# A change to a kernel

A Trainium2 kernel in raw Bass. Each change is traced through the code before it is run; then its result is given, and at the end why.

## The inputs

From the reference program:

~~~python
kernel_name = 'mk_decoder_postln_d1_seqx_r8_4ee709'
~~~

The reference program's inputs, by name, type and shape:

~~~text
x: float32 [2, 256, 128]
ctx_1024: float32 [2, 512, 128]
L0_attn_router_w: float32 [1, 128]
L0_attn_router_b: float32 [1]
L0_attn_wq: float32 [256, 128]
L0_attn_wk: float32 [256, 128]
L0_attn_wv: float32 [256, 128]
L0_xattn_Wq: float32 [16, 128, 8]
L0_xattn_bq: float32 [16, 8]
L0_xattn_Wk: float32 [16, 128, 8]
L0_xattn_bk: float32 [16, 8]
L0_xattn_Wv: float32 [16, 128, 8]
L0_xattn_bv: float32 [16, 8]
L0_xattn_Wo: float32 [128, 128]
L0_xattn_bo: float32 [128]
L0_ffn_Wg_s: float32 [256, 128]
L0_ffn_Wu_s: float32 [256, 128]
L0_ffn_Wd_s: float32 [128, 256]
L0_ffn_Wg: float32 [8, 256, 128]
L0_ffn_Wu: float32 [8, 256, 128]
L0_ffn_Wd: float32 [8, 128, 256]
L0_ffn_Wr: float32 [8, 128]
L0_ffn_rb: float32 [8]
~~~

## The kernel

This version passes the check below. Parts that the changes do not touch are left out, as marked.

~~~python
import numpy as np
import concourse.bass as bass
from concourse import mybir
from contextlib import ExitStack
F32 = mybir.dt.float32
BF16 = mybir.dt.bfloat16
F32R = mybir.dt.float32r
ALU = mybir.AluOpType
ACT = mybir.ActivationFunctionType
AX = mybir.AxisListType
P = 128
B, T, S, D = 2, 256, 512, 128
H, DH = 16, 8
INNER, EXPERTS = 256, 8
FFNS = EXPERTS + 1
TT, SC, IC = T // P, S // P, INNER // P
KEEP = T // 2
EPS = 1e-5
SCALE = 1.0 / float(np.sqrt(DH))
BF16_ONES = float(np.array([0x3F803F80], np.uint32).view(np.float32)[0])
Q_PART = [0, 0, 0, 1, 1, 2]
K_PART = [0, 1, 2, 0, 1, 0]
# ... lines 23 to 54 stand in the diff
        def sb(name, shape, dt=F32):
            return ctx.enter_context(nc.sbuf_tensor(name, shape, dt))
        def sem(name):
            return ctx.enter_context(nc.semaphore(name))
        x_sb = sb("x_sb", [P, B * TT, D])
# ... lines 60 to 62 left out
        ctx_sb = sb("ctx_sb", [P, B * S])
        wqb_sb, wkb_sb = sb("wqb_sb", [P, P + 1]), sb("wkb_sb", [P, P + 1])
        wq_sb, bq_sb, wk_sb, bk_sb = wqb_sb[:, 0:P], wqb_sb[:, P:P + 1], wkb_sb[:, 0:P], wkb_sb[:, P:P + 1]
        wv_sb = sb("wv_sb", [P, H * DH])
# ... lines 67 to 70 left out
        wg_sb = sb("wg_sb", [P, FFNS, INNER])
        wu_sb = sb("wu_sb", [P, FFNS, INNER])
        wd_sb = sb("wd_sb", [P, FFNS, IC, D])
        wg_hi, wg_lo, wu_hi, wu_lo = (sb(n, [P, FFNS, INNER], F32R) for n in ("wg_hi", "wg_lo", "wu_hi", "wu_lo"))
        ident = sb("ident", [P, P])
        ident_b = sb("ident_b", [P, P], BF16)
        earlier = sb("earlier", [P, TT, T])
        earlier8 = sb("earlier8", [P, TT, EXPERTS, EXPERTS])
        all_one = sb("all_one", [P, T])
        pick = sb("pick", [P, 2, 2, P])
# ... lines 81 to 84 left out
        rw_wide = sb("rw_wide", [P, B * TT, P])
# ... lines 86 to 89 left out
        pre_ln = sb("pre_ln", [P, B * TT, D])
        x1 = sb("x1", [P, B * TT, D])
        x1_bo = sb("x1_bo", [P, B * TT, D])
        x1t = sb("x1t", [P, B, T])
        k_part = sb("k_part", [P, B, 3, S], BF16)
        k_rest = sb("k_rest", [P, B, S])
        q_part = sb("q_part", [P, B, 3, T], BF16)
        q_rest = sb("q_rest", [P, B, T])
        k_pack = sb("k_pack", [PACK, B, H, S], BF16)
        q_pack = sb("q_pack", [PACK, B, H, T], BF16)
        v_aug = sb("v_aug", [P, B, SC, H, 32])
        neg_max = sb("neg_max", [P, B * GROUPS, TT, GROUPS])
        max_rest = sb("max_rest", [P, TT, GROUPS])
        max_part = sb("max_part", [P, 2, TT, 3, GROUPS], BF16)
        max_t = sb("max_t", [3 * GROUPS, 2, T], BF16)
        probs = sb("probs", [P, 3, GROUPS, T])
        junk = probs[:, :, :, :].rearrange("p s j t -> p (s j) t")
        o_sb = sb("o_sb", [P, 2, T])
        inv_den = sb("inv_den", [P, T])
        ht = sb("ht", [P, T])
        x2 = sb("x2", [P, B * TT, D])
        x2t = sb("x2t", [P, B, T])
        x2t_hi, x2t_lo = sb("x2t_hi", [P, B, T], F32R), sb("x2t_lo", [P, B, T], F32R)
        logits = sb("logits", [P, TT, EXPERTS])
# ... lines 114 to 121 left out
        silu = sb("silu", [P, 2, IC * T])
        scaled = sb("scaled", [P, 2, TT * D])
        hidden = sb("hidden", [P, 2, IC, T])
        out_sb = x1
        ring = [ctx.enter_context(nc.psum_tensor(f"ring{i}", [P, 2, 512], F32)) for i in range(2)]
        e_bank = [ctx.enter_context(nc.psum_tensor(f"e_bank{i}", [P, 512], F32)) for i in range(2)]
        o_bank, y_bank = (ctx.enter_context(nc.psum_tensor(n, [P, 512], F32)) for n in ("o_bank", "y_bank"))
        g_bank, u_bank = ring[1][:, 0, :], ring[1][:, 1, :]
        ld = {n: sem("ld_" + n) for n in ("row", "x0", "x1", "flip0", "flip1", "ctx0", "ctx1", "wk", "wv", "wq", "wo",
                                          "bias", "wg", "wu", "wd")}
        consts = sem("consts")
        pads = sem("pads")
        v_blank = sem("v_blank")
# ... lines 135 to 140 stand in the diff
        v_ready = sem("v_ready")
# ... lines 142 to 148 stand in the diff
        w_hi, w_lo = sem("w_hi"), sem("w_lo")
        g_full, u_full, y_full = sem("g_full"), sem("u_full"), sem("y_full")
        silu_done, hidden_ready, y_free = (sem(n) for n in ("silu_done", "hidden_ready", "y_free"))
# ... lines 152 to 159 stand in the diff
        @block.sync
        def _(sp):
            def load(name, dst, src):
                sp.dma_start(dst, src).then_inc(ld[name], 16)
            load("row", row_sb[:, :], row_router.to_broadcast([P, D + 1]))
# ... lines 165 to 169 left out
            def pack_k(b):
                for n, part in sorted(enumerate(K_PART), key=lambda x: x[1]):
                    sp.wait_ge((k1_ready, k2_ready, k3_ready)[part], b + 1)
                    if n == 0:
                        sp.wait_ge(pads, 2 * b + 1)
                    sp.dma_start(k_pack[DH * n:DH * (n + 1), b, :, :], k_part[:, b, part, :]).then_inc(packed[b], 16)
            def pack_q(b):
                for n, part in enumerate(Q_PART):
                    sp.wait_ge((q1_ready, q2_ready, q3_ready)[part], b + 1)
                    if n == 0:
                        sp.wait_ge(q0_pad if b == 0 else pads, 1 if b == 0 else 2)
                    sp.dma_start(q_pack[DH * n:DH * (n + 1), b, :, :], q_part[:, b, part, :]).then_inc(packed[b], 16)
            pack_k(0)
            pack_q(0)
            load("wg", wg_sb[:, :, :], w_gate)
# ... lines 185 to 191 stand in the diff
                    pack_k(1)
                if g == 1:
                    pack_q(1)
                if g == 2:
                    load("wd", wd_sb[:, :, :, :], w_down)
            out_v = out.rearrange("b (t p) d -> p (b t) d", p=P)
            for b in range(B):
                sp.wait_ge(out_ready, b + 1)
                sp.dma_start(out_v[:, TT * b:TT * b + TT, :], out_sb[:, TT * b:TT * b + TT, :]).then_inc(stored, 16)
            sp.wait_ge(stored, 16 * B)
        @block.gpsimd
        def _(pool):
            steps = [0]
            def link(ins):
                steps[0] += 1
                ins.then_inc(pool_step, 1)
                pool.wait_ge(pool_step, steps[0])
            nc.gpsimd.memset(ident[:, :], 0.0)
            nc.gpsimd.memset(earlier[:, :, :], 1.0)
            link(nc.gpsimd.memset(neg_half[:, :], -0.5))
            nc.gpsimd.affine_select(out=ident[:, :], in_=ident[:, :], compare_op=ALU.not_equal, fill=1.0, base=0,
                                    pattern=[[-1, P]], channel_multiplier=1).then_inc(consts, 1)
            nc.gpsimd.affine_select(out=earlier[:, :, :], in_=earlier[:, :, :], compare_op=ALU.is_gt, fill=0.0,
                                    base=0, pattern=[[P, TT], [-1, T]], channel_multiplier=1).then_inc(consts, 1)
            pool.wait_ge(consts, 2)
            nc.gpsimd.memset(k_pack[:, 0, :, :].rearrange("p h s -> p (h s)").bitcast(F32), BF16_ONES).then_inc(pads, 1)
            def power(k, lo, n=TT):
                pool.wait_ge(var_ready, k + 1)
                nc.gpsimd.tensor_tensor(rstd[:, lo:lo + n], var_eps[:, lo:lo + n], neg_half[:, 0:n],
                                        ALU.pow).then_inc(rstd_ready, 1)
            nc.gpsimd.memset(q_pack[:, 1, :, :].rearrange("p h s -> p (h s)").bitcast(F32), 0.0).then_inc(pads, 1)
            power(0, 0)
            nc.gpsimd.tensor_copy(ident_b[:, :], ident[:, :]).then_inc(consts, 1)
            link(nc.gpsimd.memset(v_aug[:, :, :, :, :], 0.0))
            v_heads = v_aug[:, :, :, :, :].rearrange("p b c (h a) w -> p (b c h) a w", a=2)
            for a in range(2):
                nc.gpsimd.memset(v_heads[:, :, a, 16 + DH * a:16 + DH * (a + 1)], 1.0).then_inc(v_blank, 1)
# ... lines 229 to 232 left out
            link(nc.gpsimd.memset(pick[:, :, :, :], 0.0))
            for part in range(2):
                for pair in range(2):
                    v = pick[:, part, pair, :].rearrange("p (j c) -> p j c", j=4)[:, :, 16 * pair:16 * pair + 16]
                    nc.gpsimd.affine_select(out=v, in_=v, compare_op=ALU.not_equal, fill=1.0, base=-16 * part,
# ... lines 238 to 242 left out
            for b in range(B):
                pool.wait_ge(x1_ready, b + 1)
                for t in range(TT * b, TT * b + TT):
                    last = nc.gpsimd.tensor_tensor(x1_bo[:, t, :], x1[:, t, :], bo_sb, ALU.add)
                last.then_inc(x1_bo_ready, 1)
            def split_weights(k):
                pool.wait_ge(w_hi, k + 1)
                w, hi, lo = ((wg_sb, wg_hi, wg_lo), (wu_sb, wu_hi, wu_lo))[k % 2]
                e = slice(3 * (k // 2), 3 * (k // 2) + 3)
                nc.gpsimd.tensor_tensor(lo[:, e, :], w[:, e, :], hi[:, e, :].bitcast(F32), ALU.subtract).then_inc(w_lo, 1)
            def max_parts(g):
# ... lines 254 to 267 stand in the diff
                if g < 3:
                    split_weights(2 * g)
                    split_weights(2 * g + 1)
                if g == 6:
                    power(2, 0)
            for t in range(TT):
# ... lines 274 to 283 stand in the diff
                m = f - b
                pool.wait_ge(scaled_ready, m + 1)
                if m:
# ... lines 287 to 292 stand in the diff
                act.dma_start(dst, src).then_inc(ld[name], 16)
            load("ctx0", ctx_sb[:, 0:S], ctx_t[:, 0:S])
            load("wk", wkb_sb[:, :], wk_bk)
            load("ctx1", ctx_sb[:, S:2 * S], ctx_t[:, S:2 * S])
            load("wv", wv_sb[:, :], wv)
# ... lines 298 to 301 left out
            def k1_of(b):
                act.wait_ge(k_full, b + 1)
                nc.scalar.activation(k_part[:, b, 0, :], (g_bank, u_bank)[b][:, 0:S], ACT.Identity,
                                     bias=bk_sb).then_inc(k1_ready, 1)
            def k2_of(b):
# ... lines 307 to 317 stand in the diff
            k2_of(0)
            q1_of(0)
            q2_of(0)
            k2_of(1)
            def scale_rows(f):
                b, e = divmod(f, FFNS)
                if e == FFNS - 1:
# ... lines 325 to 329 left out
                if e == 0:
                    nc.scalar.copy(scaled[:, m % 2, :], y_bank[:, 0:TT * D]).then_inc(scaled_ready, 1)
                else:
                    if e == 1:
                        act.wait_ge(weights_ready, b + 1)
                    for t in range(TT):
                        last = nc.scalar.activation(scaled[:, m % 2, D * t:D * t + D], y_bank[:, D * t:D * t + D],
                                                    ACT.Copy, scale=weight[:, b, t, e - 1:e])
                    last.then_inc(scaled_ready, 1)
            for n in range(STEPS):
                v = n - PV_LAG - 1
                if 0 <= v < UNITS and v % 8 == 7:
                    act.wait_ge(pv_done, v + 1)
                    nc.scalar.copy(o_sb[:, v // 8 % 2, :], o_bank[:, 0:T]).then_inc(o_moved, 1)
                u = n - E_LAG
                if 0 <= u < UNITS:
                    if u >= 3:
                        act.wait_ge(pv_done, u - 2)
                    for half in range(2):
                        act.wait_ge(e_full, 2 * u + half + 1)
                        nc.scalar.activation(probs[:, u % 3, 2 * half:2 * half + 2, :],
                                             e_bank[half][:, :].rearrange("p (j t) -> p j t", j=2), ACT.Exp,
                                             scale=SCALE).then_inc(exp_done, 1)
# ... lines 353 to 364 stand in the diff
                    e = slice(3 * (k // 2), 3 * (k // 2) + 3)
                    if k < 2:
                        act.wait_ge(ld[name], 16)
                    nc.scalar.copy(hi[:, e, :], w[:, e, :]).then_inc(w_hi, 1)
                if n in EXPERT_AT:
                    f = EXPERT_AT[n]
# ... lines 371 to 375 left out
        def _(dve):
            steps = [0]
            def link(ins):
                steps[0] += 1
                ins.then_inc(dve_step, 1)
# ... lines 381 to 389 stand in the diff
                link(last)
                for t in range(lo, lo + TT):
                    last = nc.vector.bn_aggr(moments[:, t, :], stats[:, t, :])
                link(last)
                nc.vector.tensor_scalar(var_eps[:, lo:lo + TT], moments[:, lo:lo + TT, 1], EPS, None,
                                        ALU.add).then_inc(var_ready, 1)
            def normalize(dst, src, lo, k, signal, value):
                dve.wait_ge(rstd_ready, k + 1)
                for t in range(lo, lo + TT):
                    last = nc.vector.tensor_scalar(dst[:, t, :], src[:, t, :], moments[:, t, 0:1], rstd[:, t:t + 1],
                                                   ALU.subtract, ALU.mult)
                last.then_inc(signal, 1)
            nc.vector.memset(warm[:, :], 0.0).then_inc(ready_to_warm, 1)
            nc.vector.memset(all_one[:, :], 1.0)
            nc.vector.memset(q_pack[:, 0, :, :].rearrange("p h s -> p (h s)").bitcast(F32), 0.0).then_inc(q0_pad, 1)
            def row_weights(b):
                dve.wait_ge(ld[f"x{b}"], 16)
                lo = TT * b
                if b == 0:
                    dve.wait_ge(ld["row"], 16)
                for t in range(lo, lo + TT):
                    last = nc.vector.tensor_tensor_reduce(junk[:, t, 0:D], x_sb[:, t, :], rw_w, 1.0, 0.0, ALU.mult,
                                                          ALU.add, rw_dot[:, t:t + 1])
                link(last)
                link(nc.vector.tensor_scalar(rw[:, lo:lo + TT], rw_dot[:, lo:lo + TT], rw_b, None, ALU.add))
                for t in range(lo, lo + TT):
                    last = nc.vector.tensor_scalar(rw_wide[:, t, :], all_one[:, 0:P], rw[:, t:t + 1], None, ALU.mult)
                last.then_inc(rw_ready, 1)
            def k_rest_of(b):
                dve.wait_ge(k1_ready, b + 1)
                nc.vector.scalar_tensor_tensor(out=k_rest[:, b, :], in0=(g_bank, u_bank)[b][:, 0:S], scalar=bk_sb,
                                               in1=k_part[:, b, 0, :], op0=ALU.add,
                                               op1=ALU.subtract).then_inc(k_rest_ready, 1)
            def k3_of(b):
                dve.wait_ge(k2_ready, b + 1)
# ... lines 425 to 435 stand in the diff
                                        ALU.subtract).then_inc(q3_ready, 1)
            def v_of(b):
                dve.wait_ge(v_full, b + 1)
# ... lines 439 to 445 stand in the diff
                    last = nc.vector.tensor_tensor(dst[:, :, :, a, DH * a:DH * (a + 1)], src[:, :, :, a, :],
                                                   bias[:, :, a, :].unsqueeze(1).to_broadcast([P, SC, H // 2, DH]), ALU.add)
                last.then_inc(v_ready, 1)
            def rank_rows(b):
                lo = TT * b
# ... lines 451 to 457 stand in the diff
                                                   accum_out=above[:, lo + t:lo + t + 1])
                    last = nc.vector.scalar_tensor_tensor(out=junk[:, 2 * (lo + t) + 1, :], in0=rows, scalar=rw[:, lo + t:lo + t + 1],
                                                          in1=earlier[:, t, :], op0=ALU.is_equal, op1=ALU.mult,
                                                          accum_out=ties[:, lo + t:lo + t + 1])
                link(last)
                link(nc.vector.tensor_tensor(rank[:, lo:lo + TT], above[:, lo:lo + TT], ties[:, lo:lo + TT], ALU.add))
                link(nc.vector.tensor_scalar(kept[:, lo:lo + TT], rank[:, lo:lo + TT], KEEP - 0.5, None, ALU.is_lt))
            def residual_1(b):
                dve.wait_ge(ld[f"flip{b}"], 16)
                for t in range(TT * b, TT * b + TT):
                    last = nc.vector.scalar_tensor_tensor(out=pre_ln[:, t, :], in0=flip_sb[:, t, :], scalar=kept[:, t:t + 1],
# ... lines 469 to 476 stand in the diff
            moments_of(pre_ln, 0, 0)
            k_rest_of(0)
            normalize(x1, pre_ln, 0, 0, x1_ready, 1)
            k3_of(0)
            copy_x1t(0)
            row_weights(1)
            k_rest_of(1)
            q_rest_of(0)
            q3_of(0)
            rank_rows(1)
            residual_1(1)
            moments_of(pre_ln, TT, 1)
# ... lines 489 to 520 stand in the diff
                link(nc.vector.tensor_scalar(e_one[:, :, :], e_neg[:, :, :], 1.0, None, ALU.add))
                link(nc.vector.reciprocal(prob[:, :, :], e_one[:, :, :]))
                rival = prob[:, :, :].unsqueeze(2).to_broadcast(shape)
                own = prob[:, :, :].unsqueeze(3).to_broadcast(shape)
                nc.vector.tensor_tensor(beat[:, :, :, :], rival, own, ALU.is_gt)
                link(nc.vector.tensor_tensor(tie8[:, :, :, :], rival, own, ALU.is_equal))
                if b == 0:
                    dve.wait_ge(consts, 8)
                link(nc.vector.tensor_tensor(tie8[:, :, :, :], tie8[:, :, :, :], earlier8[:, :, :, :], ALU.mult))
                link(nc.vector.tensor_tensor(beat[:, :, :, :], beat[:, :, :, :], tie8[:, :, :, :], ALU.add))
                link(nc.vector.tensor_reduce(rank8[:, :, :], beat[:, :, :, :], AX.X, ALU.add))
                link(nc.vector.tensor_scalar(top2[:, :, :], rank8[:, :, :], 1.5, None, ALU.is_lt))
                nc.vector.tensor_tensor(weight[:, b, :, :], prob[:, :, :], top2[:, :, :], ALU.mult).then_inc(weights_ready, 1)
            def finish(b):
                f = FFNS * (b + 1) - 1
# ... lines 536 to 538 left out
                    dve.wait_ge(weights_ready, 1)
                for t in range(TT):
                    last = nc.vector.scalar_tensor_tensor(
                        out=pre_ln[:, TT * b + t, :], in0=y_bank[:, D * t:D * (t + 1)],
                        scalar=weight[:, b, t, EXPERTS - 1:EXPERTS], in1=x2[:, TT * b + t, :], op0=ALU.mult, op1=ALU.add)
# ... lines 544 to 549 stand in the diff
                    dve.wait_ge(ring_full, place[("score", n)] + 1)
                    nc.vector.tensor_reduce(neg_max[:, n // GROUPS, :, n % GROUPS], ring_pair(("score", n))[:, :, :], AX.X,
                                            ALU.max, negate=True).then_inc(ring_free, 1)
                if n in EXPERT_AT:
                    f = EXPERT_AT[n]
                    dve.wait_ge(u_full, f + 1)
                    dve.wait_ge(silu_done, f + 1)
                    if f >= 2:
                        dve.wait_ge(y_full, f - 1)
                    nc.vector.tensor_tensor(hidden[:, f % 2, :, :].rearrange("p c t -> p (c t)"), u_bank[:, :], silu[:, f % 2, :],
                                            ALU.mult).then_inc(hidden_ready, 1)
# ... lines 561 to 578 stand in the diff
                    pe.wait_ge(ld["wk"], 16)
                nc.tensor.matmul((g_bank, u_bank)[b][:, 0:S], wk_sb, ctx_sb[:, S * b:S * b + S],
                                 start=True, stop=True).then_inc(k_full, 1)
            def v_proj(b):
# ... lines 583 to 609 stand in the diff
            spread_rows(0)
            k_proj(0)
            k_proj(1)
            v_proj(0)
            v_proj(1)
            x1T(0)
# ... lines 616 to 632 stand in the diff
                    if u >= 1:
                        pe.wait_ge(exp_done, 2 * (u - 1) + half + 1)
                    for jj in range(2):
                        h = GROUPS * (2 * half + jj) + i
                        last = nc.tensor.matmul(e_bank[half][:, T * jj:T * jj + T], k_pack[:, b, h, P * c:P * c + P],
                                                q_pack[:, b, h, :], start=True, stop=True)
                    last.then_inc(e_full, 1)
# ... lines 640 to 647 stand in the diff
                    last = nc.tensor.matmul(o_bank[32 * j:32 * j + 32, 0:T], v_aug[:, b, c, GROUPS * j + i, :],
                                            probs[:, u % 3, j, :], start=(u % 8 == 0), stop=(u % 8 == 7),
# ... lines 650 to 665 stand in the diff
                    pe.wait_ge(consts, 7)
# ... lines 667 to 692 stand in the diff
                    pe.wait_ge(w_lo, 6)
                    pe.wait_ge(ring_free, place[("score", B * H - 1)] + 1)
                pe.wait_ge(x2t_split, b + 1)
                for hi, lo, dst, full, used in ((wg_hi, wg_lo, g_bank, g_full, silu_done),
                                                (wu_hi, wu_lo, u_bank, u_full, hidden_ready)):
                    if f >= 1:
                        pe.wait_ge(used, f)
                    for c in range(IC):
                        col = slice(P * c, P * c + P)
                        for k, (w, x) in enumerate(((hi, x2t_hi), (hi, x2t_lo), (lo, x2t_hi))):
                            last = nc.tensor.matmul(dst[:, T * c:T * c + T], w[:, e, col], x[:, b, :],
                                                    start=(k == 0), stop=(k == 2))
                    last.then_inc(full, 1)
            def down(f):
                e = f % FFNS
# ... lines 708 to 714 stand in the diff
                    pe.wait_ge(scaled_ready, f - f // FFNS)
                for t in range(TT):
                    for c in range(IC):
                        last = nc.tensor.matmul(y_bank[:, D * t:D * t + D], hidden[:, f % 2, c, P * t:P * t + P],
                                                wd_sb[:, e, c, :], start=(c == 0), stop=(c == IC - 1))
                last.then_inc(y_full, 1)
            for n in range(STEPS):
                if n == 0:
                    pe.wait_ge(packed[0], 16 * 2 * SLOTS)
                if n == H:
# ... lines 725 to 744 stand in the diff
           L0_ffn_Wd_s, L0_ffn_Wg, L0_ffn_Wu, L0_ffn_Wd, L0_ffn_Wr, L0_ffn_rb):
    import concourse.bacc as bacc
    from concourse.bass_utils import run_bass_kernel_spmd
    a = np.asarray
    def rows(v):
        return a(v).reshape(B * TT, P, D).transpose(1, 0, 2)
    def by_width(w):
        return a(w).transpose(1, 2, 0).reshape(D, DH * H)
    up = [np.concatenate([a(s)[None], a(w)]) for s, w in
          ((L0_ffn_Wg_s, L0_ffn_Wg), (L0_ffn_Wu_s, L0_ffn_Wu), (L0_ffn_Wd_s, L0_ffn_Wd))]
    arrays = {
        "x_rows": rows(x),
        "x_flip": rows(a(x)[:, ::-1]),
        "row_router": np.concatenate([a(L0_attn_router_w).reshape(1, D), a(L0_attn_router_b).reshape(1, 1)], 1),
        "ctx_t": a(ctx_1024).reshape(B * S, D).T,
        "wq_bq": np.concatenate([by_width(L0_xattn_Wq), a(L0_xattn_bq).T.reshape(P, 1)], 1),
        "wk_bk": np.concatenate([by_width(L0_xattn_Wk), a(L0_xattn_bk).T.reshape(P, 1)], 1),
        "wv": a(L0_xattn_Wv).transpose(1, 0, 2).reshape(D, H * DH),
        "wo_wr": np.concatenate([a(L0_xattn_Wo), a(L0_ffn_Wr).T], 1),
        "bv_bo_br": np.concatenate([a(L0_xattn_bv).ravel(), a(L0_xattn_bo), a(L0_ffn_rb)])[None],
        "w_gate": up[0].transpose(2, 0, 1),
        "w_up": up[1].transpose(2, 0, 1),
        "w_down": up[2].reshape(FFNS, D, IC, P).transpose(3, 0, 2, 1),
# ... lines 768 to 770 left out
    args = [nc.dram_tensor(n, v.shape, mybir.dt.from_np(v.dtype), kind="ExternalInput").ap() for n, v in arrays.items()]
    args.append(nc.dram_tensor("out_dram", (B, T, D), F32, kind="ExternalOutput").ap())
# ... lines 773 to 775 left out
~~~

## The check

Each version is built for the chip and then run in the instruction-level simulator with its race detector on. The run must end, and the outputs must be finite and agree with the reference within bounds. A version can fail by a data race, a semaphore race, a deadlock, NaN or inf, wrong values, a read of memory that it has not written, or a refusal by the build. The simulator fills memory that was never written with NaN and refuses most reads of bytes that still belong to an earlier tile. The race detector takes semaphore waits and drains, with what follows from them, as order. Queue order serves between TensorE's matmuls and transposes, except in the row-tile case below; on another engine it does not order a compute instruction's write after an earlier compute instruction's read, whatever the distance. It also counts as data races, when nothing orders them, two engines on one PSUM bank and 32-partition quadrant, reads included; two matmuls from different row tiles of one tiling mode into one bank and quadrant; and two Pool instructions in which different Q7 cores both read or both write the same 16 partitions, the cores being counted from each operand's start partition. A wait on an engine's compute instruction covers its earlier compute instructions. Most reads of SBUF or PSUM bytes last written under another tensor's name are refused, padding included.

## Change 1, to the kernel above

~~~diff
--- before.py
+++ after.py
@@ -23,32 +23,34 @@
 SLOTS, MAX_ROW, PACK = len(Q_PART), 64, 96
 GROUPS = 4
 UNITS = B * GROUPS * SC
-ROUTE_AT = (37, 50)
 E_LAG, PV_LAG = 8, 9
 MAX_LAG = 1
+LATE = ((27, 30, 32, 35), (UNITS + PV_LAG, UNITS + PV_LAG + 2, UNITS + PV_LAG + 4, UNITS + PV_LAG + 5))
+ROUTE_AT = (39, UNITS + PV_LAG + 8)
 def plan():
     extras, experts = {1: [("x1T", 1)], 3: [("q", 1)]}, {}
-    for b, late in ((0, (2, 4, 6, 8)), (1, (1, 3, 5, 6))):
-        done = GROUPS * SC * (b + 1) + PV_LAG
-        for n, kind in zip(late, ("num_den", "attn_out", "x2T", "logits")):
-            extras.setdefault(done + n, []).append((kind, b))
+    for g in range(B * GROUPS):
+        extras.setdefault(GROUPS * (g + 1) + MAX_LAG, []).append(("max_rows", g))
+    for b in range(B):
+        for n, kind in zip(LATE[b], ("num_den", "attn_out", "x2T", "logits")):
+            extras.setdefault(n, []).append((kind, b))
     first = UNITS + PV_LAG
     for f in range(B * FFNS):
         experts[first + f] = f
     return extras, experts, first + B * FFNS
 EXTRAS, EXPERT_AT, STEPS = plan()
-MAX_ROWS_AT = {GROUPS * (g + 1) + MAX_LAG: g for g in range(B * GROUPS)}
-def ring_places():
-    order = [("x1T", 0), ("q", 0)]
+def bank_orders():
+    ring, side = [], [("x1T", 0), ("q", 0)]
     for n in range(STEPS):
-        order += ([("score", n)] if n < B * H else []) + EXTRAS.get(n, [])
-    last_score = order.index(("score", B * H - 1))
+        ring += [("score", n)] if n < B * H else []
+        for item in EXTRAS.get(n, []):
+            (ring if item[0] == "num_den" else side).append(item)
     places, user = {}, [0, 0]
-    for k, item in enumerate(order):
-        pair = 0 if k < 2 or k > last_score else k % 2
+    for k, item in enumerate(ring):
+        pair = k % 2 if item != ("num_den", 1) else 0
         places[item] = (k, pair, user[pair])
         user[pair] = k + 1
-    return places
+    return places, {item: k for k, item in enumerate(side)}
 def decoder_layer(nc, x_rows, x_flip, row_router, ctx_t, wq_bq, wk_bk, wv, wo_wr, bv_bo_br, w_gate, w_up, w_down, out):
     ctx = ExitStack()
     with ctx:
@@ -135,6 +137,7 @@
         q0_pad = sem("q0_pad")
         rw_ready, rw_rows, ready_to_warm = sem("rw_ready"), sem("rw_rows"), sem("ready_to_warm")
         ring_full, ring_free = sem("ring_full"), sem("ring_free")
+        side_full, side_free = sem("side_full"), sem("side_free")
         k_full, v_full = sem("k_full"), sem("v_full")
         k1_ready, k_rest_ready, k2_ready, k3_ready = (sem(n) for n in ("k1", "k_rest_r", "k2", "k3"))
         q1_ready, q2_ready, q3_ready = (sem(n) for n in ("q1", "q2", "q3"))
@@ -142,7 +145,7 @@
         var_ready, rstd_ready = sem("var_ready"), sem("rstd_ready")
         x1_ready, x1_bo_ready = sem("x1_ready"), sem("x1_bo_ready")
         packed = [sem(f"packed{b}") for b in range(B)]
-        parts_ready, rows_full, max_t_ready = sem("parts_ready"), sem("rows_full"), sem("max_t_ready")
+        parts_ready = sem("parts_ready")
         max_in = [sem(f"max_in{g}") for g in range(B * GROUPS)]
         e_full, exp_done, pv_done, o_moved = sem("e_full"), sem("exp_done"), sem("pv_done"), sem("o_moved")
         x2_ready, x2t_split, e_neg_ready = sem("x2_ready"), sem("x2t_split"), sem("e_neg_ready")
@@ -152,8 +155,10 @@
         scaled_ready, added, weights_ready = sem("scaled_ready"), sem("added"), sem("weights_ready")
         out_ready, stored = sem("out_ready"), sem("stored")
         dve_step, pool_step = sem("dve_step"), sem("pool_step")
-        places = ring_places()
+        places, side_place = bank_orders()
         place = {item: k for item, (k, _, _) in places.items()}
+        def side_bank(item):
+            return ring[0][:, 1, :] if item[0] in ("attn_out", "x2T", "logits") and item[1] == 1 else y_bank
         def ring_pair(item):
             return ring[places[item][1]]
         block = ctx.enter_context(nc.Block())
@@ -185,7 +190,7 @@
             load("wu", wu_sb[:, :, :], w_up)
             for g in range(B * GROUPS):
                 b, i = divmod(g, GROUPS)
-                sp.wait_ge(max_t_ready, g + 1)
+                sp.wait_ge(side_free, side_place[("max_rows", g)] + 1)
                 sp.dma_start(q_pack[MAX_ROW:MAX_ROW + 3, b, i:H:GROUPS, :],
                              max_t[:, g % 2, :]).then_inc(max_in[g], 16)
                 if g == 0:
@@ -254,14 +259,14 @@
                 part = max_part[:, g % 2, :, :, :]
                 pool.wait_ge(ring_free, place[("score", GROUPS * (g + 1) - 1)] + 1)
                 if g >= 2:
-                    pool.wait_ge(rows_full, g - 1)
+                    pool.wait_ge(side_full, side_place[("max_rows", g - 2)] + 1)
                 link(nc.gpsimd.tensor_copy(part[:, :, 0, :], neg_max[:, g, :, :]))
                 link(nc.gpsimd.tensor_tensor(max_rest[:, :, :], neg_max[:, g, :, :], part[:, :, 0, :], ALU.subtract))
                 link(nc.gpsimd.tensor_copy(part[:, :, 1, :], max_rest[:, :, :]))
                 nc.gpsimd.tensor_tensor(part[:, :, 2, :], max_rest[:, :, :], part[:, :, 1, :],
                                         ALU.subtract).then_inc(parts_ready, 1)
             def exp_logits(b, t):
-                pool.wait_ge(ring_free, place[("logits", b)] + 1)
+                pool.wait_ge(side_free, side_place[("logits", b)] + 1)
                 nc.gpsimd.tensor_tensor(e_neg[:, t, :], inv_e[:, t, :], logits[:, t, :], ALU.pow).then_inc(e_neg_ready, 1)
             for g in range(B * GROUPS):
                 max_parts(g)
@@ -274,10 +279,8 @@
                 exp_logits(0, t)
             for f in range(B * FFNS):
                 b, e = divmod(f, FFNS)
-                if f == 3:
+                if f == 2:
                     power(3, TT)
-                if f in (7, 8):
-                    exp_logits(1, f - 7)
                 if e == FFNS - 1:
                     power(2 + B + b, TT * b)
                     continue
@@ -287,6 +290,8 @@
                     pool.wait_ge(added, m)
                 x2_b = x2[:, TT * b:TT * b + TT, :].rearrange("p t d -> p (t d)")
                 nc.gpsimd.tensor_tensor(x2_b, x2_b, scaled[:, m % 2, :], ALU.add).then_inc(added, 1)
+                if f in (5, 6):
+                    exp_logits(1, f - 5)
         @block.scalar
         def _(act):
             def load(name, dst, src):
@@ -307,11 +312,11 @@
                 act.wait_ge(k_rest_ready, b + 1)
                 nc.scalar.copy(k_part[:, b, 1, :], k_rest[:, b, :]).then_inc(k2_ready, 1)
             def q1_of(b):
-                act.wait_ge(ring_full, place[("q", b)] + 1)
-                nc.scalar.activation(q_part[:, b, 0, :], ring_pair(("q", b))[:, 0, 0:T], ACT.Identity,
+                act.wait_ge(side_full, side_place[("q", b)] + 1)
+                nc.scalar.activation(q_part[:, b, 0, :], side_bank(("q", b))[:, 0:T], ACT.Identity,
                                      bias=bq_sb).then_inc(q1_ready, 1)
             def q2_of(b):
-                act.wait_ge(ring_free, place[("q", b)] + 1)
+                act.wait_ge(side_free, side_place[("q", b)] + 1)
                 nc.scalar.copy(q_part[:, b, 1, :], q_rest[:, b, :]).then_inc(q2_ready, 1)
             k1_of(0)
             k1_of(1)
@@ -353,12 +358,13 @@
                 if ("q", 1) in EXTRAS.get(n, []):
                     q1_of(1)
                     q2_of(1)
-                if n in MAX_ROWS_AT:
-                    g = MAX_ROWS_AT[n]
-                    act.wait_ge(rows_full, g + 1)
-                    if g >= 2:
-                        act.wait_ge(max_in[g - 2], 16)
-                    nc.scalar.copy(max_t[:, g % 2, :], y_bank[0:3 * GROUPS, 0:T // 2].bitcast(BF16)).then_inc(max_t_ready, 1)
+                for kind, k in EXTRAS.get(n, []):
+                    if kind == "max_rows":
+                        act.wait_ge(side_full, side_place[("max_rows", k)] + 1)
+                        if k >= 2:
+                            act.wait_ge(max_in[k - 2], 16)
+                        nc.scalar.copy(max_t[:, k % 2, :],
+                                       y_bank[0:3 * GROUPS, 0:T // 2].bitcast(BF16)).then_inc(side_free, 1)
                 if 4 <= n < 10:
                     k = n - 4
                     w, hi, name = ((wg_sb, wg_hi, "wg"), (wu_sb, wu_hi, "wu"))[k % 2]
@@ -381,9 +387,12 @@
                 dve.wait_ge(dve_step, steps[0])
             def from_ring(item):
                 dve.wait_ge(ring_full, place[item] + 1)
-                return ring_pair(item)[:, 0, :]
+                return ring_pair(item)
+            def from_side(item):
+                dve.wait_ge(side_full, side_place[item] + 1)
+                return side_bank(item)
             def emptied(item):
-                dve.wait_ge(ring_free, place[item] + 1)
+                dve.wait_ge(side_free, side_place[item] + 1)
             def moments_of(src, lo, k):
                 for t in range(lo, lo + TT):
                     last = nc.vector.bn_stats(stats[:, t, :], src[:, t, :])
@@ -425,11 +434,11 @@
                 nc.vector.tensor_tensor(k_part[:, b, 2, :], k_rest[:, b, :], k_part[:, b, 1, :],
                                         ALU.subtract).then_inc(k3_ready, 1)
             def q_rest_of(b):
-                rows = from_ring(("q", b))
+                rows = from_side(("q", b))
                 dve.wait_ge(q1_ready, b + 1)
                 nc.vector.scalar_tensor_tensor(out=q_rest[:, b, :], in0=rows[:, 0:T], scalar=bq_sb,
                                                in1=q_part[:, b, 0, :], op0=ALU.add,
-                                               op1=ALU.subtract).then_inc(ring_free, 1)
+                                               op1=ALU.subtract).then_inc(side_free, 1)
             def q3_of(b):
                 dve.wait_ge(q2_ready, b + 1)
                 nc.vector.tensor_tensor(q_part[:, b, 2, :], q_rest[:, b, :], q_part[:, b, 1, :],
@@ -439,7 +448,7 @@
                 if b == 0:
                     dve.wait_ge(ld["bias"], 16)
                     dve.wait_ge(v_blank, 2)
-                src = (y_bank, o_bank)[b][:, :].rearrange("p (c h a k) -> p c h a k", c=SC, a=2, k=DH)
+                src = (o_bank, e_bank[1])[b][:, :].rearrange("p (c h a k) -> p c h a k", c=SC, a=2, k=DH)
                 dst = v_aug[:, b, :, :, :].rearrange("p c (h a) w -> p c h a w", a=2)
                 bias = bv_sb.rearrange("p (h a k) -> p h a k", a=2, k=DH)
                 for a in range(2):
@@ -451,7 +460,7 @@
                 if b == 0:
                     dve.wait_ge(consts, 2)
                 dve.wait_ge(rw_rows, b + 1)
-                rows = e_bank[b][:, 0:T]
+                rows = e_bank[0][:, T * b:T * b + T]
                 for t in range(TT):
                     nc.vector.scalar_tensor_tensor(out=junk[:, 2 * (lo + t), :], in0=rows, scalar=rw[:, lo + t:lo + t + 1],
                                                    in1=all_one[:, :], op0=ALU.is_gt, op1=ALU.mult,
@@ -469,8 +478,8 @@
                                                           in1=x_sb[:, t, :], op0=ALU.mult, op1=ALU.add)
                 link(last)
             def copy_x1t(b):
-                rows = from_ring(("x1T", b))
-                nc.vector.tensor_copy(x1t[:, b, :], rows[:, 0:T]).then_inc(ring_free, 1)
+                rows = from_side(("x1T", b))
+                nc.vector.tensor_copy(x1t[:, b, :], rows[:, 0:T]).then_inc(side_free, 1)
             row_weights(0)
             rank_rows(0)
             residual_1(0)
@@ -489,32 +498,39 @@
             def x1_of_1():
                 normalize(x1, pre_ln, TT, 1, x1_ready, 2)
             chores = {0: [x1_of_1], 1: [lambda: k3_of(1)], 2: [lambda: v_of(0)], 4: [lambda: q3_of(1)], 6: [lambda: v_of(1)],
-                      ROUTE_AT[0]: [lambda: route(0)], ROUTE_AT[1]: [lambda: route(1)]}
+                      ROUTE_AT[0]: [lambda: route(0)], ROUTE_AT[1]: [lambda: route(1)],
+                      LATE[0][0]: [lambda: divide(0)], LATE[1][0] + 1: [lambda: divide(1)],
+                      LATE[0][1] + 1: [lambda: x2_of(0)], LATE[1][1] + 1: [lambda: x2_of(1)],
+                      UNITS + PV_LAG + FFNS + 1: [lambda: out_of(0)]}
             def num_den(b):
                 rows = from_ring(("num_den", b))
-                link(nc.vector.reciprocal(inv_den[:, :], rows[:, T:2 * T]))
-                nc.vector.tensor_tensor(ht[:, :], rows[:, 0:T], inv_den[:, :], ALU.mult).then_inc(ring_free, 1)
+                nc.vector.reciprocal(inv_den[:, 0:T // 2], rows[:, 1, 0:T // 2])
+            def divide(b):
+                rows = ring_pair(("num_den", b))
+                link(nc.vector.reciprocal(inv_den[:, T // 2:], rows[:, 1, T // 2:T]))
+                nc.vector.tensor_tensor(ht[:, :], rows[:, 0, 0:T], inv_den[:, :], ALU.mult).then_inc(ring_free, 1)
             def attn_out(b):
-                rows = from_ring(("attn_out", b))
+                rows = from_side(("attn_out", b))
                 lo = TT * b
                 dve.wait_ge(x1_bo_ready, b + 1)
                 nc.vector.tensor_tensor(pre_ln[:, lo:lo + TT, :], rows[:, 0:T].rearrange("p (t d) -> p t d", t=TT),
-                                        x1_bo[:, lo:lo + TT, :], ALU.add).then_inc(ring_free, 1)
+                                        x1_bo[:, lo:lo + TT, :], ALU.add).then_inc(side_free, 1)
                 emptied(("attn_out", b))
                 moments_of(pre_ln, lo, 2 + b)
-                normalize(x2, pre_ln, lo, 2 + b, x2_ready, b + 1)
+            def x2_of(b):
+                normalize(x2, pre_ln, TT * b, 2 + b, x2_ready, b + 1)
             def x2T(b):
-                rows = from_ring(("x2T", b))
+                rows = from_side(("x2T", b))
                 nc.vector.tensor_copy(x2t_hi[:, b, :], rows[:, 0:T])
-                nc.vector.tensor_copy(x2t[:, b, :], rows[:, 0:T]).then_inc(ring_free, 1)
+                nc.vector.tensor_copy(x2t[:, b, :], rows[:, 0:T]).then_inc(side_free, 1)
                 emptied(("x2T", b))
                 nc.vector.tensor_tensor(x2t_lo[:, b, :], x2t[:, b, :], x2t_hi[:, b, :].bitcast(F32),
                                         ALU.subtract).then_inc(x2t_split, 1)
             def add_router_bias(b):
-                rows = from_ring(("logits", b))
+                rows = from_side(("logits", b))
                 for t in range(TT):
                     last = nc.vector.tensor_tensor(logits[:, t, :], rows[:, EXPERTS * t:EXPERTS * (t + 1)], br_sb[:, :], ALU.add)
-                last.then_inc(ring_free, 1)
+                last.then_inc(side_free, 1)
             def route(b):
                 shape = [P, TT, EXPERTS, EXPERTS]
                 dve.wait_ge(e_neg_ready, TT * (b + 1))
@@ -544,6 +560,7 @@
                 last.then_inc(y_free, 1)
                 dve.wait_ge(y_free, b + 1)
                 moments_of(pre_ln, TT * b, 2 + B + b)
+            def out_of(b):
                 normalize(out_sb, pre_ln, TT * b, 2 + B + b, out_ready, b + 1)
             for n in range(STEPS):
                 if n < B * H:
@@ -561,18 +578,20 @@
                     if f == FFNS:
                         finish(0)
                 for kind, k in EXTRAS.get(n, []):
-                    {"num_den": num_den, "attn_out": attn_out, "x2T": x2T, "logits": add_router_bias,
-                     "x1T": copy_x1t, "q": q_rest_of}[kind](k)
+                    if kind != "max_rows":
+                        {"num_den": num_den, "attn_out": attn_out, "x2T": x2T, "logits": add_router_bias,
+                         "x1T": copy_x1t, "q": q_rest_of}[kind](k)
                 for chore in chores.get(n, []):
                     chore()
             finish(1)
+            out_of(1)
         @block.tensor
         def _(pe):
             def ring_bank(item):
                 _, pair, free = places[item]
                 if free:
                     pe.wait_ge(ring_free, free)
-                return ring[pair][:, 0, :]
+                return ring[pair]
             def k_proj(b):
                 pe.wait_ge(ld[f"ctx{b}"], 16)
                 if b == 0:
@@ -583,27 +602,31 @@
                 if b == 0:
                     pe.wait_ge(ld["wv"], 16)
                 for c in range(SC):
-                    last = nc.tensor.matmul((y_bank, o_bank)[b][:, P * c:P * c + P], ctx_sb[:, S * b + P * c:S * b + P * c + P],
+                    last = nc.tensor.matmul((o_bank, e_bank[1])[b][:, P * c:P * c + P], ctx_sb[:, S * b + P * c:S * b + P * c + P],
                                             wv_sb[:, :], start=True, stop=True)
                 last.then_inc(v_full, 1)
+            def to_side(item):
+                if side_place[item]:
+                    pe.wait_ge(side_free, side_place[item])
+                return side_bank(item)
             def transposed(item, src, ready, value):
-                dst = ring_bank(item)
+                dst = to_side(item)
                 pe.wait_ge(ready, value)
                 for t in range(TT):
                     last = nc.tensor.transpose(dst[:, P * t:P * t + P], src(t), ident[:, :])
-                last.then_inc(ring_full, 1)
+                last.then_inc(side_full, 1)
             def q_proj(b):
-                dst = ring_bank(("q", b))
+                dst = to_side(("q", b))
                 if b == 0:
                     pe.wait_ge(ld["wq"], 16)
-                pe.wait_ge(ring_free, place[("x1T", b)] + 1)
-                nc.tensor.matmul(dst[:, 0:T], wq_sb, x1t[:, b, :], start=True, stop=True).then_inc(ring_full, 1)
+                pe.wait_ge(side_free, side_place[("x1T", b)] + 1)
+                nc.tensor.matmul(dst[:, 0:T], wq_sb, x1t[:, b, :], start=True, stop=True).then_inc(side_full, 1)
             def spread_rows(b):
                 if b == 0:
                     pe.wait_ge(consts, 1)
                 pe.wait_ge(rw_ready, b + 1)
                 for t in range(TT):
-                    last = nc.tensor.transpose(e_bank[b][:, P * t:P * t + P], rw_wide[:, TT * b + t, :], ident[:, :])
+                    last = nc.tensor.transpose(e_bank[0][:, T * b + P * t:T * b + P * t + P], rw_wide[:, TT * b + t, :], ident[:, :])
                 last.then_inc(rw_rows, 1)
             def x1T(b):
                 transposed(("x1T", b), lambda t: x1[:, TT * b + t, :], x1_ready, b + 1)
@@ -616,17 +639,19 @@
             q_proj(0)
             spread_rows(1)
             def scores(n):
-                ring_bank(("score", n))
+                dst = ring_bank(("score", n))
                 if n == 0:
                     pe.wait_ge(k_rest_ready, 2)
                 b, i, j = n // H, n // GROUPS % GROUPS, n % GROUPS
                 h = GROUPS * j + i
                 for t in range(TT):
-                    last = nc.tensor.matmul(ring_pair(("score", n))[:, t, :], q_pack[:, b, h, P * t:P * t + P],
+                    last = nc.tensor.matmul(dst[:, t, :], q_pack[:, b, h, P * t:P * t + P],
                                             k_pack[:, b, h, :], start=True, stop=True)
                 last.then_inc(ring_full, 1)
             def scores_t(u):
                 b, i, c = u // (GROUPS * SC), u // SC % GROUPS, u % SC
+                if u == 0:
+                    pe.wait_ge(v_ready, B)
                 if c == 0:
                     pe.wait_ge(max_in[GROUPS * b + i], 16)
                 for half in range(2):
@@ -640,8 +665,6 @@
             def p_v(u):
                 b, i, c = u // (GROUPS * SC), u // SC % GROUPS, u % SC
                 pe.wait_ge(exp_done, 2 * u + 2)
-                if u == 0:
-                    pe.wait_ge(v_ready, B)
                 if u % 8 == 0 and u:
                     pe.wait_ge(o_moved, u // 8)
                 for j in range(4):
@@ -650,16 +673,14 @@
                                             tile_position=(0, 32 * j))
                 last.then_inc(pv_done, 1)
             def max_rows(g):
+                dst = to_side(("max_rows", g))
                 pe.wait_ge(parts_ready, g + 1)
                 if g == 0:
                     pe.wait_ge(consts, 3)
-                    pe.wait_ge(v_ready, 1)
-                else:
-                    pe.wait_ge(max_t_ready, g)
-                for t in range(TT):
-                    last = nc.tensor.transpose(y_bank[0:3 * GROUPS, 64 * t:64 * t + 64].bitcast(BF16),
+                for t in range(TT):
+                    last = nc.tensor.transpose(dst[0:3 * GROUPS, 64 * t:64 * t + 64].bitcast(BF16),
                                                max_part[:, g % 2, t, :, :].rearrange("p a j -> p (a j)"), ident_b[:, :])
-                last.then_inc(rows_full, 1)
+                last.then_inc(side_full, 1)
             def num_den(b):
                 dst = ring_bank(("num_den", b))
                 if b == 0:
@@ -667,26 +688,26 @@
                 pe.wait_ge(o_moved, 2 * b + 2)
                 for part in range(2):
                     for pair in range(2):
-                        last = nc.tensor.matmul(dst[:, T * part:T * part + T], pick[:, part, pair, :], o_sb[:, pair, :],
+                        last = nc.tensor.matmul(dst[:, part, 0:T], pick[:, part, pair, :], o_sb[:, pair, :],
                                                 start=(pair == 0), stop=(pair == 1))
                 last.then_inc(ring_full, 1)
             def attn_out(b):
-                dst = ring_bank(("attn_out", b))
+                dst = to_side(("attn_out", b))
                 if b == 0:
                     pe.wait_ge(ld["wo"], 16)
                 pe.wait_ge(ring_free, place[("num_den", b)] + 1)
                 for t in range(TT):
                     last = nc.tensor.matmul(dst[:, D * t:D * t + D], ht[:, P * t:P * t + P], wo_sb, start=True, stop=True)
-                last.then_inc(ring_full, 1)
+                last.then_inc(side_full, 1)
             def x2T(b):
                 transposed(("x2T", b), lambda t: x2[:, TT * b + t, :], x2_ready, b + 1)
             def router(b):
-                dst = ring_bank(("logits", b))
-                pe.wait_ge(ring_free, place[("x2T", b)] + 1)
+                dst = to_side(("logits", b))
+                pe.wait_ge(side_free, side_place[("x2T", b)] + 1)
                 for t in range(TT):
                     last = nc.tensor.matmul(dst[:, EXPERTS * t:EXPERTS * (t + 1)], x2t[:, b, P * t:P * t + P], wr_sb,
                                             start=True, stop=True)
-                last.then_inc(ring_full, 1)
+                last.then_inc(side_full, 1)
             def up(f):
                 b, e = divmod(f, FFNS)
                 if f == 0:
@@ -708,7 +729,7 @@
                 pe.wait_ge(hidden_ready, f + 1)
                 if f == 0:
                     pe.wait_ge(ld["wd"], 16)
-                    pe.wait_ge(max_t_ready, B * GROUPS)
+                    pe.wait_ge(side_free, side_place[("attn_out", 1)])
                 elif e == 0:
                     pe.wait_ge(y_free, f // FFNS)
                 else:
@@ -725,20 +746,17 @@
                     pe.wait_ge(packed[1], 16 * 2 * SLOTS)
                 if n < B * H:
                     scores(n)
-                for kind, k in EXTRAS.get(n, []):
-                    {"num_den": num_den, "attn_out": attn_out, "x2T": x2T, "logits": router,
-                     "x1T": x1T, "q": q_proj}[kind](k)
                 if 0 <= n - E_LAG < UNITS:
                     scores_t(n - E_LAG)
                 if 0 <= n - PV_LAG < UNITS:
                     p_v(n - PV_LAG)
-                if n in MAX_ROWS_AT:
-                    max_rows(MAX_ROWS_AT[n])
                 if n in EXPERT_AT:
-                    f = EXPERT_AT[n]
-                    up(f)
-                    if f >= 1:
-                        down(f - 1)
+                    up(EXPERT_AT[n])
+                for kind, k in EXTRAS.get(n, []):
+                    {"max_rows": max_rows, "num_den": num_den, "attn_out": attn_out, "x2T": x2T, "logits": router,
+                     "x1T": x1T, "q": q_proj}[kind](k)
+                if EXPERT_AT.get(n, 0) >= 1:
+                    down(EXPERT_AT[n] - 1)
             down(B * FFNS - 1)
 def kernel(x, ctx_1024, L0_attn_router_w, L0_attn_router_b, L0_attn_wq, L0_attn_wk, L0_attn_wv, L0_xattn_Wq, L0_xattn_bq,
            L0_xattn_Wk, L0_xattn_bk, L0_xattn_Wv, L0_xattn_bv, L0_xattn_Wo, L0_xattn_bo, L0_ffn_Wg_s, L0_ffn_Wu_s,
~~~

### Trace

1. Hunks in order.
- Planning: `LATE`, `ROUTE_AT = (39, 49)`, `max_rows` moved into `EXTRAS`, `bank_orders()` splitting "ring" from "side".
- Semaphores: `side_full`, `side_free` added; `rows_full`, `max_t_ready` removed; `side_bank` gives `y_bank`, or `ring[0][:, 1, :]` for late items of batch 1.
- SP and Pool: waits renamed; `power(3, TT)` at f=2; `exp_logits(1, ·)` after the adds of f=5, 6.
- ACT: q and max_rows read the side bank.
- DVE: q, x1T, attn_out, x2T, logits use the side; v in `(o_bank, e_bank[1])`; ranks in `e_bank[0]`; `num_den`/`divide`, `attn_out`/`x2_of`, `finish`/`out_of` split.
- PE: the matching destinations, `v_ready` moved to `scores_t(0)`, extras after `up`, `down` last.

2. Numbers. UNITS=32, first expert step 41, STEPS=59. `max_rows` g stands at n=4g+5: 5, 9, …, 29, 33. Batch 0 late items: 27, 30, 32, 35. Batch 1: 41, 43, 45, 46.
Side places: x1T0 0, q0 1, x1T1 2, q1 3, mr0–mr6 4–10, attn_out0 11, x2T0 12, mr7 13, logits0 14, attn_out1 15, x2T1 16, logits1 17.
Ring: score 0–27 at 0–27, num_den0 28 (pair 0), score 28–31 at 29–32, num_den1 33 (pair 0, free 33).

3. Do issue orders match the places? PE issues `scores(27)` then `num_den(0)` in step 27, then `scores(28)`: `ring_full` 28, 29, 30. DVE in step 27 does score 27, `num_den(0)`, then chore `divide(0)`, so `ring_free` goes 28, 29, and score 28 gives 30. The step-42 `divide(1)` gives 34. The chore keys 0, 1, 2, 4, 6, 27, 31, 39, 42, 44, 49, 51 are distinct, so no entry is overwritten.

4. Can `side_free`, now incremented by both DVE and ACT, be met by the wrong increment? PE writes item k only after `pe.wait_ge(side_free, side_place[item])`; the consumer waits `side_full` ≥ k+1 before its one increment. First: x1T0 frees to 1, q0 to 2. Middle: mr6 (ACT) makes 11, attn_out0 (DVE) 12, x2T0 13, mr7 (ACT) 14, logits0 15. Last: logits1 18. Every increment follows the previous one through a PE wait, so the values are unique.

5. Ring banks at start. `scores(1)` has free 0 on `ring[1]`, which held k projections. `pe.wait_ge(k_rest_ready, 2)` in `scores(0)` precedes it, and `k_rest_of` itself waits `k1_ready`. `ring[0]` has no earlier user now.

6. `e_bank[0]` holds both rank rows. Does `spread_rows(1)` write the bank while `rank_rows(0)` reads it? PE does `x1T(0)` before, waiting `x1_ready` ≥ 1, which DVE raises after `rank_rows(0)`. Ordered. `rank_rows(1)` against `scores_t(0)`: `pe.wait_ge(v_ready, B)` is met by `v_of(1)` at DVE step 6, after `rank_rows(1)`, and a wait covers earlier instructions.

7. `e_bank[1]` holds v of batch 1 and `o_bank` that of batch 0. Both reads are finished at `v_ready` = 2, and `scores_t(0)` and so `p_v(0)` come after. Does this block? DVE step 6 needs `ring_full` 7, PE step 6; the wait is in PE step 8. No cycle. `v_aug` is also covered.

8. `y_bank`: side items exclude each other by step 4. `down(0)` at n=42 waits `side_free` ≥ 15, thus logits0 is read. Afterwards attn_out1, x2T1, logits1 go to `ring[0][:, 1, :]`. Could that meet `num_den(1)` there? `attn_out(1)` waits `ring_free` ≥ 34, raised by the last instruction of `divide(1)`, which reads `rows[:, 0, 0:T]`; the reads of `rows[:, 1, …]` precede it. `g_bank`, `u_bank` are `ring[1]`: `up(0)` waits `ring_free` ≥ 33, past score 30 and 31.

9. `num_den` split. The first reciprocal is unlinked, and its half of `inv_den` is read in `divide`. The `link(...)` on the second reciprocal waits a later DVE instruction and so covers the first. Rewriting `inv_den` at step 41 after `divide(0)` read it: `ring_free` 29 → PE `attn_out(0)` → `side_full` 12 → DVE wait. `ht` is rewritten after `ring_full` 34, behind PE's `attn_out(0)`. In `divide`, one input is PSUM and the other SBUF; the Trainium skill allows VectorE only one PSUM tensor input, so this is legal. The two accumulation parts now sit in separate banks, so neither `start` clears the other.

10. `o_sb`: `num_den(0)` at step 27 waits `o_moved` 2 (v=15, ACT step 25). The overwrite at v=23 waits `pv_done` 24, PE step 32, behind `num_den(0)`. `num_den(1)` waits 4, ACT step 41 first thing.

11. max rows. Pool rewrites `max_part[g % 2]` after `side_full` of mr(g-2); ACT rewrites `max_t[k % 2]` after `max_in[k - 2]`; SP reads after `side_free` place+1, ACT's own copy. First: mr0 needs q1 freed at step 3. Last: mr7 needs x2T0 freed at DVE step 32, which needs x2 (step 31).
Cycle with Pool? Pool at g=6 runs `max_parts(6)`, then `power(2, 0)` waiting DVE step 30. That step needs `attn_out(0)` on PE, needing mr6 copied, needing `parts_ready` 7, already given. Then `max_parts(7)` needs score 31, which precedes `x2_of(0)` on DVE. `scores_t(28)` needs `max_in[7]` only at step 36. Closed.

12. Batch 1 late chain. PE step 43: `up(2)`, `attn_out(1)` (needs DVE step 42), `down(1)`. DVE step 43 takes moments, `var_ready` 4. Pool at f=2 has added f=0, 1 and runs `power(3, TT)`; DVE step 44 does `hidden(3)` before `x2_of(1)`, so `up(4)` is not held. If `scale_rows(1)` runs at ACT step 43 or 44 (its call is left out), either precedes what waits for it: `down(1)` is PE step 43 and needs no `x2_of(1)`. `x2T(1)` at 45 waits `x2_ready` 2.

13. `exp_logits(1, ·)` after adds 5 and 6 waits `side_free` 18, DVE step 46, which needs no Pool add beyond earlier ones. `route(1)` at 49 needs Pool add 6, hence `down(6)`, PE step 48, whose `hidden_ready` 7 is from DVE step 47. No cycle. `e_neg` rewriting follows DVE's logits1, after `route(0)`; `logits` rewriting at 46 follows `route(0)`'s wait on `e_neg_ready`.

14. Normalization splits. Between `attn_out(b)` and `x2_of(b)`, no instruction rewrites `moments` of that half. `finish(0)` at 50 and `out_of(0)` at 51 bracket Pool's `power(4, 0)` at f=8; `finish(0)` touches `pre_ln` of batch 0 only, and no later step before 51 writes it. `moments_of` links before rewriting `moments`, covering old reads. `out_of(1)` follows `finish(1)`, before which Pool reaches f=17.

15. Legality of the moved q: `q1_of` and `q_rest_of` read `y_bank` one after the other by `q1_ready`; `q2_of` waits `side_free` 2 or 4. ACT step 3 blocks only on DVE step 3, which waits `q1_ready` 2. Slices of a tensor and of `ring[0][:, 1, :]` both take two indices, as used.

16. Forecast. No open access or cycle remains. The riskiest is the shared `ring[0]` bank 1 for `attn_out(1)` while `num_den(1)` is read; it is closed by `pe.wait_ge(ring_free, place[("num_den", b)] + 1)`. Next is `e_bank` reuse, closed by `pe.wait_ge(v_ready, B)` at u=0. The left-out lines carry some residual doubt. A pass is expected.

Verdict before the run: it passes the check (chance of passing: 87 in 100).

### Result

The version passed the check.

## Why change 1 passed

A near version failed with a data race:

~~~text
PsumBankConflict: PSUM bank conflict (core 0): PE WRITE(ring0) and the earlier DVE READ(ring0) both use PSUM bank 1, partitions 0-31, and nothing orders them: the earlier instruction is DVE instruction #92 and engine PE is only synchronized with DVE instructions through #91.
Prior Instruction I-806 : DVE Reciprocal out=[dt.float32@inv_den_set+128:[[256, 128], [1, 128]]] in=[dt.float32@ring0_set+640:[[1024, 128], [1, 128]]]  update:S[dve_step]++1
[cut]
~~~

From that version to this one:

~~~diff
--- before.py
+++ after.py
@@ -500,5 +500,5 @@
             chores = {0: [x1_of_1], 1: [lambda: k3_of(1)], 2: [lambda: v_of(0)], 4: [lambda: q3_of(1)], 6: [lambda: v_of(1)],
                       ROUTE_AT[0]: [lambda: route(0)], ROUTE_AT[1]: [lambda: route(1)],
-                      LATE[0][0] + 1: [lambda: divide(0)], LATE[1][0] + 1: [lambda: divide(1)],
+                      LATE[0][0]: [lambda: divide(0)], LATE[1][0] + 1: [lambda: divide(1)],
                       LATE[0][1] + 1: [lambda: x2_of(0)], LATE[1][1] + 1: [lambda: x2_of(1)],
                       UNITS + PV_LAG + FFNS + 1: [lambda: out_of(0)]}
~~~

The weakest place is `ring[0]` around step 27. `bank_orders()` puts `("num_den", 0)` at place 28 and score 28 at place 29, so `scores(29)`, the next user of pair 0, waits for `ring_free` ≥ 29. That counter names no item. It means "num_den 0 is read" only if DVE increments in the same order as the places. `LATE[0][0]: [lambda: divide(0)]` secures this: `divide(0)` ends step 27, before the score 28 reduction, and raises `ring_free` from 28 to 29.

The near version had `LATE[0][0] + 1`. DVE then reduced score 28 first at step 28, and that increment made 29. PE was released while `divide(0)` still had to read `rows[:, 1, T // 2:T]`. The message fits: the Reciprocal reads `ring0_set+640`, which is element 128 of bank 1, as DVE instruction #92, while PE is synchronized only through #91. The PE write is likely `scores(29)` at `t` = 1; the printed message does not name it.

The deciding rule combines the code's counting with the check's PSUM bank rule, which the PSUM page of the Trainium skill also states for the hardware. `divide(1)` can stay one step late, because no score follows place 33.

The trace in hindsight. Step 3 decided it: "so `ring_free` goes 28, 29, and score 28 gives 30" is the exact order that the near version lost. It did not go on to `scores(29)`, the PE write which that order guards, and step 16 ranked `attn_out(1)` as riskiest instead. No step's conclusion proved false here, but "only" in step 15 is too strong: in ACT step 3 `q1_of(1)` also waits for `side_full` 4, which PE's `q_proj(1)` raises. Step 12 rested in part on the left-out call of `scale_rows`, and step 16 admitted doubt about left-out lines; the pass settles both for the simulator only.

To carry over. When one counter serves several users of a PSUM ring and a consumer is split so that its increment comes later, check that the increments still occur in the order of the places, and which increment really satisfies the next writer's wait.
